# Reordering the prologue transposes and the tail value projection across engines in a hand-synchronised GNN attention kernel, with finer bank waits for the Q/K projections

A Trainium2 kernel in raw Bass, reviewed for correctness before it was run.

## The reference

~~~python
import numpy as np
import jax
import jax.numpy as jnp
def _softmax(x, axis=-1):
    return jax.nn.softmax(x, axis=axis)
def _gelu(x):
    return jax.nn.gelu(x, approximate=True)
def _silu(x):
    return jax.nn.silu(x)
def _sigmoid(x):
    return jax.nn.sigmoid(x)
def _layernorm(x, axis=-1, eps=1e-05):
    m = jnp.mean(x, axis=axis, keepdims=True)
    v = jnp.var(x, axis=axis, keepdims=True)
    return (x - m) / jnp.sqrt(v + eps)
def _scatter_add(tgt, idx, src, axis=0):
    return tgt.at[idx].add(src)
def _segment_sum(src, seg, n):
    return jax.ops.segment_sum(src, seg, n)
kernel_name = 'mk_adj_preln_d1_adj_r2_2ffb13'
def setup_inputs(seed: int=0):
    np.random.seed(seed)
    _w = jnp.asarray
    def _rec_inputs():
        import jax
        import jax.numpy as jnp
        _gk = jax.random.key(seed)
        x = -0.0001538 + 1 * jax.random.normal(jax.random.fold_in(_gk, 1), (64, 128, 384), jnp.float32)
        _a = jax.random.bernoulli(jax.random.fold_in(_gk, 2), 0.125, (64, 128, 128))
        _af = _a.astype(jnp.float32)
        _af = _af * jax.random.uniform(jax.random.fold_in(_gk, 3), (64, 128, 128), jnp.float32, 0.05, 0.999992)
        adj = _af
        return (x, adj)
    x, adj = _rec_inputs()
    def _L0_gnn_setup():
        import jax, jax.numpy as jnp
        import numpy as np
        B, N, D, H = (8, 512, 384, 12)
        HD = D // H
        def _split_heads(x):
            b, n, _ = x.shape
            return x.reshape(b, n, H, HD).transpose(0, 2, 1, 3)
        key = jax.random.key(seed)
        ks = jax.random.split(key, 10)
        input_graph = jax.random.normal(ks[0], (B, N, D), dtype=jnp.float32)
        u = jax.random.uniform(ks[1], (B, N, N), dtype=jnp.float32)
        keep = jax.random.uniform(ks[2], (B, N, N)) < 0.15
        adj = jnp.where(keep, u, 0.0)
        s = 1.0 / np.sqrt(D)
        Wq = jax.random.normal(ks[3], (D, D), dtype=jnp.float32) * s
        bq = jnp.zeros((D,), dtype=jnp.float32)
        Wk = jax.random.normal(ks[4], (D, D), dtype=jnp.float32) * s
        bk = jnp.zeros((D,), dtype=jnp.float32)
        Wv = jax.random.normal(ks[5], (D, D), dtype=jnp.float32) * s
        bv = jnp.zeros((D,), dtype=jnp.float32)
        beta = jnp.asarray(0.1, dtype=jnp.float32)
        return {'input_graph': input_graph, 'adj': adj, 'Wq': Wq, 'bq': bq, 'Wk': Wk, 'bk': bk, 'Wv': Wv, 'bv': bv, 'beta': beta}
    _L0_gnn_all = _L0_gnn_setup()
    _L0_gnn_in = {k: v for k, v in _L0_gnn_all.items() if k in ('Wq', 'bq', 'Wk', 'bk', 'Wv', 'bv', 'beta')}
    del _L0_gnn_all
    return {'x': x, 'adj': adj, 'L0_gnn_Wq': _L0_gnn_in['Wq'], 'L0_gnn_bq': _L0_gnn_in['bq'], 'L0_gnn_Wk': _L0_gnn_in['Wk'], 'L0_gnn_bk': _L0_gnn_in['bk'], 'L0_gnn_Wv': _L0_gnn_in['Wv'], 'L0_gnn_bv': _L0_gnn_in['bv'], 'L0_gnn_beta': _L0_gnn_in['beta']}
def reference(x, adj, L0_gnn_Wq, L0_gnn_bq, L0_gnn_Wk, L0_gnn_bk, L0_gnn_Wv, L0_gnn_bv, L0_gnn_beta):
    import jax
    import jax.numpy as jnp
    def _L0_gnn_ref(input_graph, adj, Wq, bq, Wk, bk, Wv, bv, beta):
        import jax, jax.numpy as jnp
        import numpy as np
        B, N, D, H = (8, 512, 384, 12)
        HD = D // H
        def _split_heads(x):
            b, n, _ = x.shape
            return x.reshape(b, n, H, HD).transpose(0, 2, 1, 3)
        q = _split_heads(input_graph @ Wq + bq)
        k = _split_heads(input_graph @ Wk + bk)
        v = _split_heads(input_graph @ Wv + bv)
        scores = jnp.einsum('bhqd,bhkd->bhqk', q, k) / jnp.sqrt(jnp.asarray(HD, input_graph.dtype))
        adj_e = adj[:, None, :, :]
        scores = scores + beta * adj_e
        scores = jnp.where(adj_e > 0, scores, jnp.asarray(-9000000000000000.0, scores.dtype))
        probs = jax.nn.softmax(scores, axis=-1)
        out = jnp.einsum('bhqk,bhkd->bhqd', probs, v)
        return out.transpose(0, 2, 1, 3).reshape(input_graph.shape[0], input_graph.shape[1], D)
    h = jnp.maximum(_layernorm(x, axis=-1), 0.0)
    x = x + _L0_gnn_ref(h, adj, L0_gnn_Wq, L0_gnn_bq, L0_gnn_Wk, L0_gnn_bk, L0_gnn_Wv, L0_gnn_bv, L0_gnn_beta)
    return x
_drawn_inputs = setup_inputs
def setup_inputs(seed=0):
    import zlib
    import numpy as np
    out = dict(_drawn_inputs(seed))
    spreads = {'L0_gnn_bq': (0.0, 0.8), 'L0_gnn_bk': (0.0, 0.8), 'L0_gnn_bv': (0.0, 0.1)}
    factors = {}
    for name, (base, spread) in spreads.items():
        noise = np.random.default_rng([zlib.crc32(name.encode()), seed]).standard_normal(out[name].shape)
        drawn = base * np.exp(spread * noise) if base else spread * noise
        out[name] = jnp.asarray(drawn.astype(out[name].dtype))
    for name, factor in factors.items():
        out[name] = (out[name] * factor).astype(out[name].dtype)
    return out
~~~

## The kernel before

This version passed the check below.

~~~python
from contextlib import ExitStack
import concourse.bass as bass
from concourse import mybir
F32 = mybir.dt.float32
F32R = mybir.dt.float32r
ALU = mybir.AluOpType
ACT = mybir.ActivationFunctionType
AX = mybir.AxisListType
HEADS = 12
GROUP = 4
EPS = 1e-5
MASKED = -9.0e15
RING = 4
QK_UNITS = 6
UNIT_A = [0, 2, 4, 5]
UNIT_B = [1, 3]
def gnn_attention(nc, x, adj, wq, bq, wk, bk, wv, bv, beta, out):
    B, N, D = x.shape
    HD = D // HEADS
    P = 128
    KC = D // P
    HC = P // HD
    NG = B // GROUP
    SCALE = float(HD) ** -0.5
    assert N == P and D % P == 0 and P % HD == 0 and KC == 3 and HC == 4 and NG == 16
    FIRST_LOOP, LAST_LOOP = 2, NG - 3
    x_v = x.rearrange("(g s) t d -> t g s d", s=GROUP)
    adj_v = adj.rearrange("(g s) q k -> q g s k", s=GROUP)
    with ExitStack() as ctx:
        def sb(name, shape, dt=F32):
            return ctx.enter_context(nc.sbuf_tensor(name, shape, dt))
        def pb(name, shape):
            return ctx.enter_context(nc.psum_tensor(name, shape, F32))
        def sem(name):
            return ctx.enter_context(nc.semaphore(name))
        w_raw = sb("w_raw", [P, KC, 3 * D])
        w_hi = sb("w_hi", [P, KC, 3 * D], F32R)
        w_lo = sb("w_lo", [P, KC, 3 * D], F32R)
        ident = sb("ident", [P, P])
        bq_raw = sb("bq_raw", [P, KC])
        bq_scaled = sb("bq_scaled", [P, KC])
        bk_col = sb("bk_col", [P, KC])
        bv_rows = sb("bv_rows", [P, D])
        beta_col = sb("beta_col", [P, 1])
        minus_half = sb("minus_half", [P, 1])
        eps_col = sb("eps_col", [P, 1])
        x_ring = sb("x_ring", [P, RING * GROUP * D])
        bn6 = sb("bn6", [P, GROUP, 6])
        meanvar = sb("meanvar", [P, GROUP, 2])
        var_eps = sb("var_eps", [P, GROUP])
        rstd = sb("rstd", [P, GROUP])
        xhat = sb("xhat", [P, GROUP, D])
        h_hi = [sb(f"h_hi{i}", [P, KC, GROUP * N], F32R) for i in range(2)]
        h_lo = [sb(f"h_lo{i}", [P, KC, GROUP * N], F32R) for i in range(2)]
        qk = [sb(f"qk{i}", [P, QK_UNITS, GROUP * N]) for i in range(2)]
        adj_in = [sb(f"adj_in{i}", [P, GROUP, N]) for i in range(2)]
        mask_term = sb("mask_term", [P, GROUP, N])
        bias = [sb(f"bias{i}", [P, GROUP, N]) for i in range(2)]
        probs = sb("probs", [P, 2, HC, KC, N])
        v = sb("v", [P, 2, D])
        negmax = sb("negmax", [P, 2, HEADS])
        rowsum = sb("rowsum", [P, 2, HEADS])
        rinv = sb("rinv", [P, HEADS])
        probsT = sb("probsT", [P, KC, HC * N])
        outT = sb("outT", [P, D])
        y = sb("y", [P, 2, D])
        S_ps = pb("S_ps", [P, HC, 512])
        PT_ps = pb("PT_ps", [P, 2, 512])
        G_ps = pb("G_ps", [P, 2, 512])
        outT_ps = S_ps[:, 0, 0:D]
        out_ps = PT_ps[:, 1, 0:D]
        w_loaded, const_loaded = [sem(f"w_loaded{c}") for c in range(3)], sem("const_loaded")
        ident_zeroed, ident_ready = sem("ident_zeroed"), sem("ident_ready")
        consts_set = sem("consts_set")
        w_hi_ready, w_lo_ready = sem("w_hi_ready"), sem("w_lo_ready")
        bq_ready = sem("bq_ready")
        x_loaded = [sem(f"x_loaded{i}") for i in range(2)]
        adj_loaded = [sem(f"adj_loaded{i}") for i in range(2)]
        bn6_ready, stats_ready, eps_added, rstd_ready = sem("bn6_ready"), sem("stats_ready"), sem("eps_added"), sem("rstd_ready")
        xhat_ready, hT_in_psum = sem("xhat_ready"), sem("hT_in_psum")
        h_hi_stored, h_lo_stored = sem("h_hi_stored"), sem("h_lo_stored")
        qk_in_psum, qk_stored = sem("qk_in_psum"), sem("qk_stored")
        mask_ready, bias_ready = sem("mask_ready"), sem("bias_ready")
        v_in_psum, v_stored = sem("v_in_psum"), sem("v_stored")
        scores_in_psum, masked, negmax_ready = sem("scores_in_psum"), sem("masked"), sem("negmax_ready")
        probs_ready = [sem(f"probs_ready{m}") for m in range(KC)]
        pT_in_psum = [sem(f"pT_in_psum{m}") for m in range(KC)]
        pT_stored = [sem(f"pT_stored{m}") for m in range(KC)]
        pv_done = [sem(f"pv_done{m}") for m in range(KC)]
        outT_stored, out_in_psum = sem("outT_stored"), sem("out_in_psum")
        rinv_ready, normalised, y_ready = sem("rinv_ready"), sem("normalised"), sem("y_ready")
        out_written = [sem(f"out_written{i}") for i in range(2)]
        class Slot:
            def __init__(self, i, off, s):
                self.i, self.off, self.s = i, off, s
                self.static = isinstance(i, int)
                n = 2 * i + off if self.static else FIRST_LOOP
                self.T = -1 <= n <= NG - 2
                self.P = 0 <= n <= NG - 1
                self.A = 1 <= n <= NG
                self.O = 0 <= 4 * (n - 1) + s - 1 < B
                self.par = off % 2
                self.t = self.count(1)
                self.a = self.count(-1)
                self.o = self.a - 1
                if self.static and not self.T:
                    self.t = B
                if self.static and n > NG:
                    self.a = B
            def count(self, d):
                return 8 * self.i + (4 * (self.off + d) + self.s)
            def groups(self, d):
                return 2 * self.i + (self.off + d)
            def pairs(self, d):
                return self.i + ((self.off + d) // 2 + 1)
            def units(self, u):
                return 12 * self.i + (QK_UNITS * self.off + u)
            def ring(self, d, s=0):
                half, low = (self.off + d) // 2, (self.off + d) % 2
                return ((self.i + half) % (RING // 2)) * (2 * GROUP * D) + (low * GROUP + s) * D
        def hT_bank(z):
            if z.static and not z.A:
                return S_ps[:, z.s, 0:D]
            return G_ps[:, 0 if z.s < 2 else 1, 0:D]
        def started(count):
            return not isinstance(count, int) or count > 0
        def slots(eng, body):
            for n in range(-1, FIRST_LOOP):
                for s in range(GROUP):
                    body(Slot(n // 2, n % 2, s))
            with eng.Fori(FIRST_LOOP // 2, (LAST_LOOP + 1) // 2) as i:
                for off in range(2):
                    for s in range(GROUP):
                        body(Slot(i, off, s))
            for n in range(LAST_LOOP + 1, NG + 1):
                for s in range(GROUP):
                    body(Slot(n // 2, n % 2, s))
            body(Slot((NG + 1) // 2, (NG + 1) % 2, 0))
        block = ctx.enter_context(nc.Block())
        @block.sync
        def _(sp):
            sp.dma_start(x_ring[:, 0:GROUP * D].rearrange("p (s d) -> p s d", s=GROUP), x_v[:, 0, :, :]).then_inc(x_loaded[0], 16)
            for c, w in enumerate((wq, wk, wv)):
                sp.dma_start(w_raw[:, :, c * D:(c + 1) * D], w.rearrange("(k p) n -> p k n", p=P)).then_inc(w_loaded[c], 16)
            with nc.allow_non_contiguous_dma(reason="bias columns, once"):
                sp.dma_start(bq_raw[:, :], bq.rearrange("(m p) -> p m", p=P)).then_inc(const_loaded, 16)
                sp.dma_start(bk_col[:, :], bk.rearrange("(m p) -> p m", p=P)).then_inc(const_loaded, 16)
            sp.dma_start(bv_rows[:, :], bv.rearrange("(a n) -> a n", a=1).broadcast_to([P, D])).then_inc(const_loaded, 16)
            sp.dma_start(beta_col[:, :], beta.rearrange("(a n) -> a n", a=1).broadcast_to([P, 1])).then_inc(const_loaded, 16)
            def slot(z):
                if z.O:
                    sp.wait_ge(y_ready, z.o + 1)
                    sp.dma_start(out[bass.ds(z.o, 1), :, :].rearrange("b t d -> t (b d)"),
                                 y[:, (z.s - 1) % 2, :]).then_inc(out_written[(z.s - 1) % 2], 16)
                if z.T and z.s == 0:
                    if started(z.groups(0)):
                        sp.wait_ge(bias_ready, z.groups(0))
                    sp.dma_start(adj_in[(z.par + 1) % 2][:, :, :],
                                 adj_v[:, bass.ds(z.groups(1), 1), :, :].rearrange("q g s k -> q (g s) k")).then_inc(adj_loaded[(z.par + 1) % 2], 16)
                    if not (z.static and z.groups(2) >= NG):
                        if started(z.t):
                            sp.wait_ge(stats_ready, z.t)
                        if started(z.count(-1)):
                            sp.wait_ge(y_ready, z.count(-1))
                        sp.dma_start(x_ring[:, bass.ds(z.ring(2), GROUP * D)].rearrange("p (s d) -> p s d", s=GROUP),
                                     x_v[:, bass.ds(z.groups(2), 1), :, :].rearrange("t g s d -> t (g s) d")).then_inc(x_loaded[z.par], 16)
            slots(sp, slot)
            for q in out_written:
                sp.wait_ge(q, 16 * B // 2)
        @block.gpsimd
        def _(pool):
            nc.gpsimd.memset(minus_half[:, :], -0.5).then_inc(consts_set, 1)
            nc.gpsimd.memset(eps_col[:, :], EPS).then_inc(consts_set, 1)
            nc.gpsimd.memset(ident[:, :], 0.0).then_inc(ident_zeroed, 1)
            pool.wait_ge(ident_zeroed, 1)
            nc.gpsimd.affine_select(out=ident[:, :], in_=ident[:, :], compare_op=ALU.not_equal, fill=1.0, base=0,
                                    pattern=[[-1, P]], channel_multiplier=1).then_inc(ident_ready, 1)
            pool.wait_ge(consts_set, 2)
            def slot(z):
                e = z.s
                if z.T:
                    pool.wait_ge(stats_ready, z.t + 1)
                    nc.gpsimd.tensor_tensor(var_eps[:, e:e + 1], meanvar[:, e, 1:2], eps_col[:, :], ALU.add).then_inc(eps_added, 1)
                    pool.wait_ge(eps_added, z.t + 1)
                    if started(z.t - 3):
                        pool.wait_ge(xhat_ready, z.t - 3)
                    nc.gpsimd.tensor_tensor(rstd[:, e:e + 1], var_eps[:, e:e + 1], minus_half[:, :], ALU.pow).then_inc(rstd_ready, 1)
                if z.O:
                    e = (z.s - 1) % 2
                    xs = x_ring[:, bass.ds(z.ring(-1, z.s - 1) if z.s else z.ring(-2, GROUP - 1), D)]
                    pool.wait_ge(normalised, z.o + 1)
                    nc.gpsimd.tensor_tensor(y[:, e, :], y[:, e, :], xs, ALU.add).then_inc(y_ready, 1)
            slots(pool, slot)
        @block.scalar
        def _(act):
            def weights_high(c):
                act.wait_ge(w_loaded[c], 16)
                nc.scalar.copy(w_hi[:, :, c * D:(c + 1) * D], w_raw[:, :, c * D:(c + 1) * D]).then_inc(w_hi_ready, 1)
            weights_high(0)
            weights_high(1)
            def store_probsT(z, m):
                act.wait_ge(pT_in_psum[m], z.o + 1)
                if started(z.o):
                    act.wait_ge(pv_done[m], z.o)
                nc.scalar.copy(probsT[:, m, :], PT_ps[:, m % 2, :]).then_inc(pT_stored[m], 1)
            def store_qk(z, u):
                bank = G_ps[:, 0 if u in UNIT_A else 1, :]
                act.wait_ge(qk_in_psum, z.units(u + 1))
                if started(z.count(-1) - z.s):
                    act.wait_ge(scores_in_psum, z.count(-1) - z.s)
                if u < KC:
                    nc.scalar.activation(qk[z.par][:, u, :], bank, ACT.Identity, bias=bq_scaled[:, u:u + 1],
                                         scale=SCALE).then_inc(qk_stored, 1)
                else:
                    nc.scalar.activation(qk[z.par][:, u, :], bank, ACT.Identity,
                                         bias=bk_col[:, u - KC:u - KC + 1]).then_inc(qk_stored, 1)
            def exponentials(z, m):
                e = z.s % 2
                if m == 0:
                    act.wait_ge(negmax_ready, z.a + 1)
                    if started(z.a - 1):
                        act.wait_ge(rinv_ready, z.a - 1)
                for j in range(HC):
                    s = probs[:, e, j, m, :]
                    last = nc.scalar.activation(s, s, ACT.Exp, bias=negmax[:, e, j * KC + m:j * KC + m + 1],
                                                accum_out=rowsum[:, e, m * HC + j:m * HC + j + 1])
                last.then_inc(probs_ready[m], 1)
            def high_part(z):
                act.wait_ge(hT_in_psum, z.t + 1)
                nc.scalar.activation(h_hi[(z.par + 1) % 2][:, :, z.s * N:(z.s + 1) * N],
                                     hT_bank(z).rearrange("p (k t) -> p k t", k=KC), ACT.Relu).then_inc(h_hi_stored, 1)
            def slot(z):
                if z.O:
                    for m in range(KC):
                        store_probsT(z, m)
                if z.A:
                    exponentials(z, 0)
                if z.P:
                    store_qk(z, UNIT_A[z.s])
                if z.T and z.s >= 2:
                    high_part(z)
                if z.A:
                    exponentials(z, 1)
                    exponentials(z, 2)
                if z.P and z.s < 2:
                    store_qk(z, UNIT_B[z.s])
                if z.T and z.s < 2:
                    high_part(z)
                if z.static and z.T and not z.P and z.s == GROUP - 1:
                    weights_high(2)
                    act.wait_ge(const_loaded, 64)
                    nc.scalar.mul(bq_scaled[:, :], bq_raw[:, :], SCALE).then_inc(bq_ready, 1)
                    act.wait_ge(bq_ready, 1)
            slots(act, slot)
        @block.vector
        def _(dve):
            def weights_low(c):
                dve.wait_ge(w_hi_ready, c + 1)
                ws = slice(c * D, (c + 1) * D)
                nc.vector.tensor_tensor(w_lo[:, :, ws], w_raw[:, :, ws], w_hi[:, :, ws].bitcast(F32), ALU.subtract).then_inc(w_lo_ready, 1)
            def statistics(z):
                if z.s == 0:
                    dve.wait_ge(x_loaded[(z.par + 1) % 2], 16 * z.pairs(1))
                nc.vector.bn_stats(bn6[:, z.s, :], x_ring[:, bass.ds(z.ring(1, z.s), D)]).then_inc(bn6_ready, 1)
                dve.wait_ge(bn6_ready, 1).then_inc(bn6_ready, -1)
                nc.vector.bn_aggr(meanvar[:, z.s, :], bn6[:, z.s, :]).then_inc(stats_ready, 1)
            def normalise(z):
                dve.wait_ge(rstd_ready, z.t + 1)
                if started(z.t - 3):
                    dve.wait_ge(hT_in_psum, z.t - 3)
                nc.vector.tensor_scalar(xhat[:, z.s, :], x_ring[:, bass.ds(z.ring(1, z.s), D)], meanvar[:, z.s, 0:1],
                                        rstd[:, z.s:z.s + 1], ALU.subtract, ALU.mult).then_inc(xhat_ready, 1)
            def low_part(z):
                hs = slice(z.s * N, (z.s + 1) * N)
                dve.wait_ge(h_hi_stored, z.t + 1)
                nc.vector.scalar_tensor_tensor(out=h_lo[(z.par + 1) % 2][:, :, hs], in0=hT_bank(z).rearrange("p (k t) -> p k t", k=KC),
                                               scalar=0.0, in1=h_hi[(z.par + 1) % 2][:, :, hs].bitcast(F32),
                                               op0=ALU.max, op1=ALU.subtract).then_inc(h_lo_stored, 1)
            def slot(z):
                e, eo = z.s % 2, (z.s - 1) % 2
                ahead = z.static and z.T and not z.A
                first = ahead and not z.P
                if ahead and z.s == 0:
                    group = [Slot(z.i, z.off, s) for s in range(GROUP)]
                    for w in group:
                        statistics(w)
                    for w in group:
                        normalise(w)
                    if first:
                        weights_low(0)
                if z.A:
                    dve.wait_ge(scores_in_psum, z.a + 1)
                    if z.s == 0:
                        dve.wait_ge(bias_ready, z.groups(0))
                    if started(z.a - 1):
                        dve.wait_ge(pT_in_psum[2], z.a - 1)
                    nc.vector.tensor_tensor(probs[:, e, :, :, :], S_ps[:, :, 0:KC * N].rearrange("p j (m k) -> p j m k", m=KC),
                                            bias[(z.par + 1) % 2][:, z.s, :].unsqueeze(1).unsqueeze(1).broadcast_to([P, HC, KC, N]),
                                            ALU.add).then_inc(masked, 1)
                    dve.wait_ge(masked, z.a + 1)
                    nc.vector.tensor_reduce(negmax[:, e, :], probs[:, e, :, :, :].rearrange("p j m k -> p (j m) k"), axis=AX.X,
                                            op=ALU.max, negate=True).then_inc(negmax_ready, 1)
                    dve.wait_ge(v_in_psum, z.a + 1)
                    if started(z.a - 1):
                        dve.wait_ge(pv_done[2], z.a - 1)
                    nc.vector.tensor_tensor(v[:, e, :], G_ps[:, 1, 0:D], bv_rows[:, :], ALU.add).then_inc(v_stored, 1)
                if z.T and z.A:
                    statistics(z)
                if z.T and z.A and not z.O:
                    normalise(z)
                if z.O:
                    dve.wait_ge(pv_done[2], z.o + 1)
                    if started(z.o):
                        dve.wait_ge(out_in_psum, z.o)
                    nc.vector.tensor_copy(outT[:, :], outT_ps).then_inc(outT_stored, 1)
                    dve.wait_ge(probs_ready[2], z.o + 1)
                    if started(z.o):
                        dve.wait_ge(normalised, z.o)
                    nc.vector.reciprocal(rinv[:, :], rowsum[:, eo, :]).then_inc(rinv_ready, 1)
                    if z.T:
                        normalise(z)
                    dve.wait_ge(rinv_ready, z.o + 1)
                    dve.wait_ge(out_in_psum, z.o + 1)
                    if z.s == 0:
                        done = 4 * z.i + (2 * (z.off - 1) - 1)
                    else:
                        done = 4 * z.i + (2 * (z.off - 1) + (z.s - 1) // 2)
                    if started(done):
                        dve.wait_ge(out_written[eo], 16 * done)
                    nc.vector.tensor_tensor(y[:, eo, :].rearrange("p (h d) -> p h d", d=HD), out_ps.rearrange("p (h d) -> p h d", d=HD),
                                            rinv[:, :].unsqueeze(2).broadcast_to([P, HEADS, HD]), ALU.mult).then_inc(normalised, 1)
                if z.T:
                    low_part(z)
                if first and z.s == GROUP - 1:
                    weights_low(1)
                    weights_low(2)
                    dve.wait_ge(const_loaded, 64)
                if z.P and z.s == GROUP - 1:
                    dve.wait_ge(adj_loaded[z.par], 16 * z.pairs(0))
                    if started(z.groups(0)):
                        dve.wait_ge(bias_ready, z.groups(0))
                    nc.vector.tensor_scalar(mask_term[:, :, :], adj_in[z.par][:, :, :], 0.0, MASKED, ALU.is_le, ALU.mult).then_inc(mask_ready, 1)
                    dve.wait_ge(mask_ready, z.groups(1))
                    if started(z.count(-1) - z.s):
                        dve.wait_ge(masked, z.count(-1) - z.s)
                    nc.vector.scalar_tensor_tensor(out=bias[z.par][:, :, :], in0=adj_in[z.par][:, :, :], scalar=beta_col[:, 0:1],
                                                   in1=mask_term[:, :, :], op0=ALU.mult, op1=ALU.add).then_inc(bias_ready, 1)
            slots(dve, slot)
        @block.tensor
        def _(pe):
            pe.wait_ge(ident_ready, 1)
            def terms(par, k, cols, rows):
                hi, lo = h_hi[par], h_lo[par]
                return ((w_hi[:, k, cols], hi[:, k, rows]), (w_lo[:, k, cols], hi[:, k, rows]), (w_hi[:, k, cols], lo[:, k, rows]))
            def qk_matmuls(z, u, part):
                pairs = [t for k in range(KC) for t in terms(z.par, k, slice(u * P, (u + 1) * P), slice(0, GROUP * N))]
                bank = 0 if u in UNIT_A else 1
                if part[0] == 0:
                    if z.static and z.units(u) in (0, KC):
                        pe.wait_ge(w_lo_ready, 1 + u // KC)
                    if bank == 1:
                        if z.A:
                            pe.wait_ge(v_stored, z.a + 1)
                    else:
                        if z.s == 0 or (z.T and z.A):
                            pe.wait_ge(h_lo_stored, z.t)
                        if started(z.units(u)):
                            pe.wait_ge(qk_stored, z.units(u))
                for n in part:
                    last = nc.tensor.matmul(G_ps[:, bank, :], pairs[n][0], pairs[n][1], start=(n == 0), stop=(n == len(pairs) - 1))
                if part[-1] == len(pairs) - 1:
                    last.then_inc(qk_in_psum, 1)
            def transpose_probs(z, m):
                pe.wait_ge(probs_ready[m], z.o + 1)
                if m == 2:
                    pe.wait_ge(pT_stored[0], z.o + 1)
                elif m == 1 and started(z.o):
                    pe.wait_ge(normalised, z.o)
                elif started(z.o):
                    pe.wait_ge(pT_stored[2], z.o)
                for j in range(HC):
                    last = nc.tensor.transpose(PT_ps[:, m % 2, j * N:(j + 1) * N], probs[:, (z.s - 1) % 2, j, m, :], ident[:, :])
                last.then_inc(pT_in_psum[m], 1)
            def probs_times_v(z, m):
                pe.wait_ge(pT_stored[m], z.o + 1)
                for j in range(HC):
                    h = m * HC + j
                    last = nc.tensor.matmul(outT_ps[j * HD:(j + 1) * HD, m * N:(m + 1) * N], v[:, (z.s - 1) % 2, h * HD:(h + 1) * HD],
                                            probsT[:, m, j * N:(j + 1) * N], start=True, stop=True, tile_position=(0, j * HD))
                last.then_inc(pv_done[m], 1)
            def slot(z):
                if z.A:
                    if z.s == 0:
                        pe.wait_ge(qk_stored, z.units(-1))
                    if z.static and z.a == 0:
                        pe.wait_ge(h_lo_stored, z.t)
                    if started(z.a):
                        pe.wait_ge(masked, z.a)
                    if started(z.a - 1):
                        pe.wait_ge(outT_stored, z.a - 1)
                    ts = slice(z.s * N, (z.s + 1) * N)
                    qk_a = qk[(z.par + 1) % 2]
                    for m in range(KC):
                        if z.s == 0 and m == KC - 1:
                            pe.wait_ge(qk_stored, z.units(0))
                        for j in range(HC):
                            rs = slice(j * HD, (j + 1) * HD)
                            last = nc.tensor.matmul(S_ps[:, j, m * N:(m + 1) * N], qk_a[rs, m, ts], qk_a[rs, KC + m, ts],
                                                    start=True, stop=True, tile_position=(j * HD, 0))
                    last.then_inc(scores_in_psum, 1)
                if z.O:
                    transpose_probs(z, 0)
                if z.A:
                    if z.T or z.s == 0:
                        pe.wait_ge(h_lo_stored, z.t)
                    if z.s == 0 or z.P:
                        pe.wait_ge(qk_stored, z.units(UNIT_A[z.s]) if z.P else QK_UNITS * NG)
                    if z.static and z.a == 0:
                        pe.wait_ge(w_lo_ready, 3)
                    if started(z.a):
                        pe.wait_ge(v_stored, z.a)
                    pairs = [(hh, ww) for k in range(KC)
                             for ww, hh in terms((z.par + 1) % 2, k, slice(2 * D, 3 * D), slice(z.s * N, (z.s + 1) * N))]
                    for n, (hh, ww) in enumerate(pairs):
                        last = nc.tensor.matmul(G_ps[:, 1, 0:D], hh, ww, start=(n == 0), stop=(n == len(pairs) - 1))
                    last.then_inc(v_in_psum, 1)
                if z.O:
                    transpose_probs(z, 1)
                    if z.A:
                        pe.wait_ge(masked, z.a + 1)
                    pe.wait_ge(v_stored, z.o + 1)
                    probs_times_v(z, 0)
                    transpose_probs(z, 2)
                    probs_times_v(z, 1)
                if z.P:
                    qk_matmuls(z, UNIT_A[z.s], range(0, 4))
                if z.O:
                    probs_times_v(z, 2)
                if z.P:
                    qk_matmuls(z, UNIT_A[z.s], range(4, 9))
                if z.O:
                    pe.wait_ge(outT_stored, z.o + 1)
                    pe.wait_ge(pT_stored[1], z.o + 1)
                    for m in range(KC):
                        last = nc.tensor.transpose(out_ps[:, m * N:(m + 1) * N], outT[:, m * N:(m + 1) * N], ident[:, :])
                    last.then_inc(out_in_psum, 1)
                if z.P and z.s < 2:
                    qk_matmuls(z, UNIT_B[z.s], range(0, 9))
                if z.T:
                    pe.wait_ge(xhat_ready, z.t + 1)
                    bank_used = z.t - GROUP + 1 if z.static and not z.A else z.t
                    if started(bank_used):
                        pe.wait_ge(h_lo_stored, bank_used)
                    if not z.A:
                        pass
                    elif z.P and z.s < 2:
                        pe.wait_ge(qk_stored, z.units(UNIT_A[z.s] + 1))
                    elif z.s >= 2:
                        pe.wait_ge(v_stored, z.a + 1)
                    for k in range(KC):
                        last = nc.tensor.transpose(hT_bank(z)[:, k * N:(k + 1) * N], xhat[:, z.s, k * P:(k + 1) * P], ident[:, :])
                    last.then_inc(hT_in_psum, 1)
            slots(pe, slot)
_INS = ['x', 'adj', 'L0_gnn_Wq', 'L0_gnn_bq', 'L0_gnn_Wk', 'L0_gnn_bk', 'L0_gnn_Wv', 'L0_gnn_bv', 'L0_gnn_beta']
def kernel(**inputs):
    import numpy as _np
    import concourse.bacc as _bacc
    from concourse import mybir as _mybir
    from concourse.bass_utils import run_bass_kernel_spmd as _run
    nc = _bacc.Bacc("TRN2", target_bir_lowering=False, num_devices=1)
    arrays, args = {}, []
    for name in _INS:
        a = _np.ascontiguousarray(inputs[name])
        if a.ndim == 0:
            a = a.reshape(1)
        arrays[f"in_{name}_dram"] = a
        args.append(nc.dram_tensor(f"in_{name}_dram", a.shape, _mybir.dt.from_np(a.dtype), kind="ExternalInput").ap())
    out = nc.dram_tensor("out_0_dram", inputs["x"].shape, _mybir.dt.from_np(_np.dtype("float32")), kind="ExternalOutput").ap()
    gnn_attention(nc, *args, out)
    r = _run(nc, [arrays], core_ids=[0])
    return r.results[0]["out_0_dram"]
~~~

## The change

The change shortens the two ends of the software pipeline. While no attention is running yet (groups -1 and 0), the transposes of the normalised rows and their ReLU high part go to the front of each slot, and the Q/K units alternate between the two G_ps banks, each waiting only for the previous user of its own bank. In the last attention group, which has no Q/K projection, the value projection moves behind the probs-times-V matmuls on TensorE and behind the outT copy on VectorE, so that the output chain of the previous graph goes first. The steady loop keeps its instruction order.

~~~diff
--- before.py
+++ after.py
@@ -229,23 +229,25 @@
                 act.wait_ge(hT_in_psum, z.t + 1)
                 nc.scalar.activation(h_hi[(z.par + 1) % 2][:, :, z.s * N:(z.s + 1) * N],
                                      hT_bank(z).rearrange("p (k t) -> p k t", k=KC), ACT.Relu).then_inc(h_hi_stored, 1)
             def slot(z):
+                if z.T and not z.A:
+                    high_part(z)
                 if z.O:
                     for m in range(KC):
                         store_probsT(z, m)
                 if z.A:
                     exponentials(z, 0)
                 if z.P:
                     store_qk(z, UNIT_A[z.s])
-                if z.T and z.s >= 2:
+                if z.T and z.A and z.s >= 2:
                     high_part(z)
                 if z.A:
                     exponentials(z, 1)
                     exponentials(z, 2)
                 if z.P and z.s < 2:
                     store_qk(z, UNIT_B[z.s])
-                if z.T and z.s < 2:
+                if z.T and z.A and z.s < 2:
                     high_part(z)
                 if z.static and z.T and not z.P and z.s == GROUP - 1:
                     weights_high(2)
                     act.wait_ge(const_loaded, 64)
@@ -275,8 +277,13 @@
                 dve.wait_ge(h_hi_stored, z.t + 1)
                 nc.vector.scalar_tensor_tensor(out=h_lo[(z.par + 1) % 2][:, :, hs], in0=hT_bank(z).rearrange("p (k t) -> p k t", k=KC),
                                                scalar=0.0, in1=h_hi[(z.par + 1) % 2][:, :, hs].bitcast(F32),
                                                op0=ALU.max, op1=ALU.subtract).then_inc(h_lo_stored, 1)
+            def values(z):
+                dve.wait_ge(v_in_psum, z.a + 1)
+                if started(z.a - 1):
+                    dve.wait_ge(pv_done[2], z.a - 1)
+                nc.vector.tensor_tensor(v[:, z.s % 2, :], G_ps[:, 1, 0:D], bv_rows[:, :], ALU.add).then_inc(v_stored, 1)
             def slot(z):
                 e, eo = z.s % 2, (z.s - 1) % 2
                 ahead = z.static and z.T and not z.A
                 first = ahead and not z.P
@@ -299,12 +306,10 @@
                                             ALU.add).then_inc(masked, 1)
                     dve.wait_ge(masked, z.a + 1)
                     nc.vector.tensor_reduce(negmax[:, e, :], probs[:, e, :, :, :].rearrange("p j m k -> p (j m) k"), axis=AX.X,
                                             op=ALU.max, negate=True).then_inc(negmax_ready, 1)
-                    dve.wait_ge(v_in_psum, z.a + 1)
-                    if started(z.a - 1):
-                        dve.wait_ge(pv_done[2], z.a - 1)
-                    nc.vector.tensor_tensor(v[:, e, :], G_ps[:, 1, 0:D], bv_rows[:, :], ALU.add).then_inc(v_stored, 1)
+                if z.A and (z.P or not z.O):
+                    values(z)
                 if z.T and z.A:
                     statistics(z)
                 if z.T and z.A and not z.O:
                     normalise(z)
@@ -312,8 +317,10 @@
                     dve.wait_ge(pv_done[2], z.o + 1)
                     if started(z.o):
                         dve.wait_ge(out_in_psum, z.o)
                     nc.vector.tensor_copy(outT[:, :], outT_ps).then_inc(outT_stored, 1)
+                    if z.A and not z.P:
+                        values(z)
                     dve.wait_ge(probs_ready[2], z.o + 1)
                     if started(z.o):
                         dve.wait_ge(normalised, z.o)
                     nc.vector.reciprocal(rinv[:, :], rowsum[:, eo, :]).then_inc(rinv_ready, 1)
@@ -360,13 +367,16 @@
                         pe.wait_ge(w_lo_ready, 1 + u // KC)
                     if bank == 1:
                         if z.A:
                             pe.wait_ge(v_stored, z.a + 1)
+                        elif started(z.units(u - 1)):
+                            pe.wait_ge(qk_stored, z.units(u - 1))
                     else:
                         if z.s == 0 or (z.T and z.A):
                             pe.wait_ge(h_lo_stored, z.t)
-                        if started(z.units(u)):
-                            pe.wait_ge(qk_stored, z.units(u))
+                        before = z.units(u - (u - 1 in UNIT_B))
+                        if started(before):
+                            pe.wait_ge(qk_stored, before)
                 for n in part:
                     last = nc.tensor.matmul(G_ps[:, bank, :], pairs[n][0], pairs[n][1], start=(n == 0), stop=(n == len(pairs) - 1))
                 if part[-1] == len(pairs) - 1:
                     last.then_inc(qk_in_psum, 1)
@@ -387,9 +397,39 @@
                     h = m * HC + j
                     last = nc.tensor.matmul(outT_ps[j * HD:(j + 1) * HD, m * N:(m + 1) * N], v[:, (z.s - 1) % 2, h * HD:(h + 1) * HD],
                                             probsT[:, m, j * N:(j + 1) * N], start=True, stop=True, tile_position=(0, j * HD))
                 last.then_inc(pv_done[m], 1)
+            def transpose_xhat(z):
+                pe.wait_ge(xhat_ready, z.t + 1)
+                bank_used = z.t - GROUP + 1 if z.static and not z.A else z.t
+                if started(bank_used):
+                    pe.wait_ge(h_lo_stored, bank_used)
+                if not z.A:
+                    pass
+                elif z.P and z.s < 2:
+                    pe.wait_ge(qk_stored, z.units(UNIT_A[z.s] + 1))
+                elif z.s >= 2:
+                    pe.wait_ge(v_stored, z.a + 1)
+                for k in range(KC):
+                    last = nc.tensor.transpose(hT_bank(z)[:, k * N:(k + 1) * N], xhat[:, z.s, k * P:(k + 1) * P], ident[:, :])
+                last.then_inc(hT_in_psum, 1)
+            def values(z):
+                if z.T or z.s == 0:
+                    pe.wait_ge(h_lo_stored, z.t)
+                if z.s == 0 or z.P:
+                    pe.wait_ge(qk_stored, z.units(UNIT_A[z.s]) if z.P else QK_UNITS * NG)
+                if z.static and z.a == 0:
+                    pe.wait_ge(w_lo_ready, 3)
+                if started(z.a):
+                    pe.wait_ge(v_stored, z.a)
+                pairs = [(hh, ww) for k in range(KC)
+                         for ww, hh in terms((z.par + 1) % 2, k, slice(2 * D, 3 * D), slice(z.s * N, (z.s + 1) * N))]
+                for n, (hh, ww) in enumerate(pairs):
+                    last = nc.tensor.matmul(G_ps[:, 1, 0:D], hh, ww, start=(n == 0), stop=(n == len(pairs) - 1))
+                last.then_inc(v_in_psum, 1)
             def slot(z):
+                if z.T and not z.A:
+                    transpose_xhat(z)
                 if z.A:
                     if z.s == 0:
                         pe.wait_ge(qk_stored, z.units(-1))
                     if z.static and z.a == 0:
@@ -409,22 +449,10 @@
                                                     start=True, stop=True, tile_position=(j * HD, 0))
                     last.then_inc(scores_in_psum, 1)
                 if z.O:
                     transpose_probs(z, 0)
-                if z.A:
-                    if z.T or z.s == 0:
-                        pe.wait_ge(h_lo_stored, z.t)
-                    if z.s == 0 or z.P:
-                        pe.wait_ge(qk_stored, z.units(UNIT_A[z.s]) if z.P else QK_UNITS * NG)
-                    if z.static and z.a == 0:
-                        pe.wait_ge(w_lo_ready, 3)
-                    if started(z.a):
-                        pe.wait_ge(v_stored, z.a)
-                    pairs = [(hh, ww) for k in range(KC)
-                             for ww, hh in terms((z.par + 1) % 2, k, slice(2 * D, 3 * D), slice(z.s * N, (z.s + 1) * N))]
-                    for n, (hh, ww) in enumerate(pairs):
-                        last = nc.tensor.matmul(G_ps[:, 1, 0:D], hh, ww, start=(n == 0), stop=(n == len(pairs) - 1))
-                    last.then_inc(v_in_psum, 1)
+                if z.A and (z.P or not z.O):
+                    values(z)
                 if z.O:
                     transpose_probs(z, 1)
                     if z.A:
                         pe.wait_ge(masked, z.a + 1)
@@ -437,30 +465,20 @@
                 if z.O:
                     probs_times_v(z, 2)
                 if z.P:
                     qk_matmuls(z, UNIT_A[z.s], range(4, 9))
+                if z.A and not (z.P or not z.O):
+                    values(z)
                 if z.O:
                     pe.wait_ge(outT_stored, z.o + 1)
                     pe.wait_ge(pT_stored[1], z.o + 1)
                     for m in range(KC):
                         last = nc.tensor.transpose(out_ps[:, m * N:(m + 1) * N], outT[:, m * N:(m + 1) * N], ident[:, :])
                     last.then_inc(out_in_psum, 1)
                 if z.P and z.s < 2:
                     qk_matmuls(z, UNIT_B[z.s], range(0, 9))
-                if z.T:
-                    pe.wait_ge(xhat_ready, z.t + 1)
-                    bank_used = z.t - GROUP + 1 if z.static and not z.A else z.t
-                    if started(bank_used):
-                        pe.wait_ge(h_lo_stored, bank_used)
-                    if not z.A:
-                        pass
-                    elif z.P and z.s < 2:
-                        pe.wait_ge(qk_stored, z.units(UNIT_A[z.s] + 1))
-                    elif z.s >= 2:
-                        pe.wait_ge(v_stored, z.a + 1)
-                    for k in range(KC):
-                        last = nc.tensor.transpose(hT_bank(z)[:, k * N:(k + 1) * N], xhat[:, z.s, k * P:(k + 1) * P], ident[:, :])
-                    last.then_inc(hT_in_psum, 1)
+                if z.T and z.A:
+                    transpose_xhat(z)
             slots(pe, slot)
 _INS = ['x', 'adj', 'L0_gnn_Wq', 'L0_gnn_bq', 'L0_gnn_Wk', 'L0_gnn_bk', 'L0_gnn_Wv', 'L0_gnn_bv', 'L0_gnn_beta']
 def kernel(**inputs):
     import numpy as _np
~~~

## The check

The check is the build for the chip, then a run in the instruction-level simulator with its race detector on. The run must end, and the outputs must be finite and agree with the reference within bounds. The ways it can end:

A. it passes
B. a data race: two accesses to the same memory (SBUF, PSUM or DRAM) that nothing orders, a PSUM bank conflict among them
C. a semaphore race: a wait that different increments can meet, or an increment or clear that is not ordered with a wait and can change what the wait sees
D. deadlock or hang: instructions wait on each other for ever, whether the build finds the cycle, the simulator stops, or the run times out
E. NaN or inf turns up in an output or on the way
F. wrong values: finite, but they differ from the reference by more than the check allows
G. a read of memory that was never written or still holds another tile's data, or an access out of bounds
H. the build refuses the kernel: no space, an operand or instruction that the hardware rules do not allow, or a check of the builder such as low-precision accumulation
I. the chip stops the program with an error

## The review, before the run

Notation: slot n, s has `t = 4(n+1)+s`, `a = 4(n-1)+s`, `o = a-1`, `units(u) = 6n+u`. The front move applies to n = -1 and 0, the tail move to n = 16. n = 17 has O only.

**G_ps banks in n = 0 (least trusted place).** TensorE order is T(4), QK0, QK1 | T(5), QK2, QK3 | T(6), QK4 | T(7), QK5. ACT stores the units in order 0 to 5.
- Bank 0 holds units 0, 2, 4, 5. `before = z.units(u - (u - 1 in UNIT_B))` parses as `(u-1) in UNIT_B`, giving waits of 0, 1, 3, 5 on `qk_stored`. These are exactly "unit 0 stored", "unit 2 stored" and "unit 4 stored".
- Bank 1 holds units 1 and 3. The new `elif started(z.units(u - 1))` gives no wait for unit 1 (first use) and `qk_stored >= 2` for unit 3, so unit 1 is out. Without this branch the weaker bank-0 wait would leave unit 3 unordered; the branch closes that.

**Same waits in the loop and in n = 15.**
- u=2 now waits for `units(1)`, and unit 0 was bank 0's last Q/K user. With T, the intervening hT is covered by `pe.wait_ge(h_lo_stored, z.t)`.
- In n = 15 no hT intervenes, and the s=0 wait for 64 covers the older ones.
- Bank 1 is still guarded. V waits for `units(UNIT_A[z.s])`, which is 6n+2 at s=1, so unit 1 is stored. UNIT_B waits for `v_stored >= a+1`.

**S_ps in the prologue.** T(4+s) rewrites bank s after `h_lo_stored >= s+1`. DVE's low part follows ACT's high part through `h_hi_stored`, so both readers are done. The scores at a=0 wait for `h_lo_stored >= 8`.

**Prologue deadlock.**
- T(4) needs `xhat_ready >= 5`. DVE normalises all four graphs of group 1 at n=0, s=0, needing only x_loaded, rstd and `hT_in_psum` 1 to 4, with the x load and those transposes from n = -1.
- ACT's order high(4), store0, store1, high(5), … matches TensorE's order.
- Of the stores, QK2 needs only store0, and QK3 only store1. There is no cycle.

**h buffers.** n=0 writes h[1] while Q/K reads h[0]. h[0] is first overwritten by T(8) in n=1, which TensorE still issues after Q/K of group 0 and V(a). `if z.T and z.A: transpose_xhat(z)` keeps that order.

**Tail, n = 16, a = 60..63.**
- TensorE: scores(a), transposes of o with P·V(o), V(a), output transpose(o).
- DVE: masked and negmax(a), outT(o), v(a), rinv(o), normalise output(o).
- V(a) needs `v_stored >= a`, already met by the wait for `o+1` before P·V. At s=0 it also needs 96 stored units and 64 low parts.
- DVE's outT needs `pv_done[2] >= o+1`, which does not depend on V(a). DVE's v(a) then needs `v_in_psum >= a+1`, which TensorE issues before its `outT_stored` wait. No cycle.
- ACT's store_probsT(o) comes before exponentials(a), and neither waits on V.
- `v[:, z.s % 2]` was last read for graph a-2. DVE has already waited for `pv_done[2] >= a`, stronger than the required a-1.
- G_ps bank 1 is rewritten only after DVE read V(a-1). Other concurrent traffic is in S_ps and PT_ps.

**Counts.** The predicates `z.A and (z.P or not z.O)` and its complement emit V exactly once per graph on each engine, 64 in all. DVE's tail form, `z.A and not z.P` inside O, agrees because O is true throughout n=16. n=17 waits for `v_stored >= 64`, supplied by n=16, s=3. high_part and transpose_xhat also split cleanly on `z.A`, 64 each.

**Accumulation.** Each V group is contiguous in its own bank. Split Q/K groups are interleaved only with work in other banks. The PSUM page of the Trainium skill says a `first_mm` clears its bank's bits over the written quadrants; no second group opens in a bank with one pending.

**Build, numerics.** Shapes, dtypes, operands and the hi/lo arithmetic are unchanged. The new wait values have the same affine form as existing ones, and the helper functions are local to each engine. No new read precedes its write.

Chances: A 93, B 2.5, C 0.5, D 2, E 0.3, F 0.7, G 0.4, H 0.5, I 0.1.

Forecast: A

## The result

The version passed the check.

## An earlier try

An earlier version of this change failed with a data race:

~~~text
PsumBankConflict: PSUM bank conflict (core 0): Activation READ(G_ps) and the earlier PE WRITE(G_ps) both use PSUM bank 7, partitions 0-31, and nothing orders them: the earlier instruction is PE instruction #53 and engine Activation is only synchronized with PE instructions through #33. Two engines may not access one 2048-byte PSUM bank within the same 32-partition quadrant at the same time, reads included and whether or not their bytes overlap (here partitions 0-127 on PE and 0-127 on Activation): the bank is one single-ported RAM per partition and the hardware does not arbitrate. On trn2 the NEFF runs to completion and NRT reports TRAINIUM_NC_ERROR_TYPE_PSUM_COLLISION (NRT_EXEC_COMPLETED_WITH_ERR, code 1004), a colliding read can return corrupted data and a colliding Activation or DVE write is mostly dropped; measured for every pairing of a PE write, an Activation read or write and a DVE read or write in one block, clean across quadrants and across banks. Order the two with a semaphore wait, or put them on different banks. (neuron-cc's scheduler fences such pairs, in a pass concourse does not run; Tile serializes the accesses to each PSUM bank.)
[cut]
~~~

From that version to this one:

~~~diff
--- before.py
+++ after.py
@@ -368,6 +368,8 @@
                     if bank == 1:
                         if z.A:
                             pe.wait_ge(v_stored, z.a + 1)
+                        elif started(z.units(u - 1)):
+                            pe.wait_ge(qk_stored, z.units(u - 1))
                     else:
                         if z.s == 0 or (z.T and z.A):
                             pe.wait_ge(h_lo_stored, z.t)
~~~

## Which parts matter

Each of these was run through the same check:

- the change without its part at lines 441 to 462 (from `if z.O:`) of the kernel before: failed with a data race ("PsumBankConflict: PSUM bank conflict (core 0): Activation READ(S_ps) and the earlier PE WRITE(S_ps) both use PSUM bank 0, partitions 0-31, and nothing orders them: the earlier instruction is PE instruction #6 and engine Activation is only synchronized with PE instructions through #3. Two engines may not access one 2048-byte PSUM bank within the same 32-partition quadrant at the same time, reads included and whether or not their bytes overlap (here partitions 0-127 on PE and 0-127 on Activation): the bank is one single-ported RAM per partition and the har")

## Why

The earlier try and the left-out run both place the risk in PSUM banks rewritten by TensorE while ScalarE still reads them. By bank count, `S_ps` takes banks 0 to 3, `PT_ps` 4 and 5, and `G_ps` 6 and 7. Bank 7 is therefore `G_ps[:, 1]`, the bank of `UNIT_B = [1, 3]`.

**Units 1 and 3 in group 0.** The kernel before waited for `z.units(u)` ahead of unit 2, that is `qk_stored >= 2`. TensorE runs in order, so that wait also showed unit 1 stored before unit 3 refilled bank 7. The change relaxes it through `before = z.units(u - (u - 1 in UNIT_B))` to `qk_stored >= 1`, which is enough for bank 6 but says nothing about bank 7.

In group 0 `z.A` is false, so the `v_stored` wait does not apply either. The new branch `elif started(z.units(u - 1)):` makes unit 3 wait for `qk_stored >= 2`. That value proves unit 1 was read, because ScalarE stores the units in order.

The earlier try lacked exactly these two lines. Counting only TensorE matmuls and transposes from 1:
- #1 to #12 are T(0) to T(3), the transposes of group 0's rows, three instructions each.
- #13 to #15 are T(4), #16 to #24 unit 0, #25 to #33 unit 1.
- #34 to #36 are T(5), #37 to #45 unit 2, #46 to #54 unit 3.

"Only synchronized with PE instructions through #33" is then ScalarE's read of unit 1, and #53 lies in unit 3. Bank and numbers agree.

**One emission of each transpose.** `transpose_xhat` now runs at the head of a slot under `z.T and not z.A` and at its end under `z.T and z.A`. Leaving out the last hunk kept the old `if z.T:` block beside the new head call, so slot n = -1, s = 0 issued the transposes twice. The first copy is #1 to #3 and raises `hT_in_psum` to 1, which releases `high_part`. The second copy is #4 to #6 and rewrites bank 0 of `S_ps` with no wait on its readers, because `bank_used` is -3. The report names #6 against a reader synchronised through #3, which matches. It also supports the numbering above.

**`S_ps` reuse between groups.** T(4+s) rewrites bank s after `h_lo_stored >= s + 1`. VectorE's low part waits on `h_hi_stored`, so ScalarE's read is over too. Scores for a = 0 wait for `h_lo_stored >= 8`. T(4+s) also waits for `xhat_ready >= 5 + s`, and VectorE issues those normalisations after all four low parts of group 0, so in program order that wait already stands behind the same readers; no run loosens either wait.

**Tail, n = 16.** TensorE issues V(a) after `probs_times_v(z, 2)` and before its wait on `outT_stored`. VectorE copies outT, then runs `values(z)`, then waits on `out_in_psum`. V(a) needs `v_stored >= a`, given by VectorE's previous slot, so no cycle forms. If TensorE alone placed V(a) after the output transposes, VectorE would still proceed, since outT is copied first. With VectorE's `values` ahead of outT instead, TensorE's V(a) would still precede its outT wait. What must not be mixed is VectorE waiting for V(a) before outT while TensorE emits V(a) after the output transposes (not run).

**Not settled.** No run isolates the tail move or the relaxed bank-0 wait. The left-out run also dropped the tail's V(a) on TensorE, but the conflict came first. The orders there rest on reading the code and on the full pass.

## On a chip

The pass does not show that the reordering shortens the run on a chip; nothing shown measures that. The bank orders rely on one `then_inc` on the last of several matmuls; the skill's TensorE page reports that matmuls finish in program order, which supports this for silicon.

## The review in hindsight

The forecast was right. The deciding step was the bank-by-bank count for n = 0, above all "Without this branch the weaker bank-0 wait would leave unit 3 unordered; the branch closes that." The earlier try confirms it: without the branch the check reports bank 7, with ScalarE synchronised only through unit 1's last matmul.

The line "high_part and transpose_xhat also split cleanly on `z.A`, 64 each" matters for `transpose_xhat`: the left-out run broke that half of the split and conflicted in bank 0. No run breaks the split of `high_part`. The tail argument was worked with the correct counts, but no run tests it by itself.

## What to carry to other kernels

When a semaphore wait is relaxed for one PSUM bank, list every other bank whose reuse that wait was silently ordering through the engine's program order, and give each its own wait. Check this first in the prologue, where a guard such as `z.A` switches off the steady-state wait. When a block moves to another place in a slot, confirm that the old and new conditions split every trip exactly once, because a second emission can rewrite a bank that its reader has just been released to read.
